# A change to a kernel

A Trainium2 kernel in raw Bass. Each change is traced through the code before it is run; then its result is given, and at the end why.

## The inputs

The reference program's inputs, by name, type and shape:

~~~text
x: float32 [4, 2048, 512]
ctx_1024: float32 [4, 77, 512]
mask_1x1xSxS2_bk0: bool [1, 1, 2048, 77]
L0_xattn_Wq: float32 [512, 512]
L0_xattn_bq: float32 [512]
L0_xattn_Wk: float32 [512, 512]
L0_xattn_bk: float32 [512]
L0_xattn_Wv: float32 [512, 512]
L0_xattn_bv: float32 [512]
L0_xattn_Wo: float32 [512, 512]
L0_xattn_bo: float32 [512]
L0_ffn_w_gate: float32 [1408, 512]
L0_ffn_w_up: float32 [1408, 512]
L0_ffn_w_down: float32 [512, 1408]
~~~

## The kernel

This version passes the check below. Parts that the changes do not touch are left out, as marked.

~~~python
from collections import namedtuple
from contextlib import ExitStack
import concourse.bass as bass
from concourse import mybir
ALU = mybir.AluOpType
ACT = mybir.ActivationFunctionType
AX_X = mybir.AxisListType.X
F32 = mybir.dt.float32
BF16 = mybir.dt.bfloat16
U32 = mybir.dt.uint32
P = 128
BANK = 512
QUAD = 32
FP4_BLOCK = 16
LN_EPS = 1e-5
SCALE_FLOOR = 1e-12
MASKED = -float(2 ** 60)
EXPONENT_BITS = 0x7F800000
MAGIC = 1.5 * 2 ** 22
TIES_DOWN = 1.0 + 2.0 ** -22
def at_least(eng, sem, value):
    if not isinstance(value, int) or value > 0:
        eng.wait_ge(sem, value)
Job = namedtuple("Job", "name src val mag tot res sc nb gain exponent magic done read")
class Steps:
    def __init__(self, eng, sem):
        self.eng, self.sem, self.count, self.last = eng, sem, 0, None
    def did(self, instruction, signal=None, value=None):
        if signal is None:
            self.count += 1
            signal, value = self.sem, self.count
        instruction.then_inc(signal, 1)
        self.last = signal, value
        return self.last
    def after(self, step=None):
        signal, value = step or self.last
        self.eng.wait_ge(signal, value)
    def restart(self):
        if self.count:
            self.eng.wait_ge(self.sem, self.count)
            self.eng.sem_clear(self.sem)
        self.count, self.last = 0, None
def xattn_fp4_ffn_kernel(nc, x, ctx, mask, wq, bq, wk, bk, wv, bv, wo, bo, w_gate, w_up, w_down, out):
    BATCH, SEQ, D = x.shape
    KEYS = ctx.shape[1]
    INNER = w_gate.shape[0]
    DK = 32
    HEADS = D // DK
    KC = D // P
    IC = INNER // P
    GH = P // DK
    GROUPS = HEADS // GH
    GW = GH * KEYS
    PC = 3
    PW = -(-GW // PC)
    P_OFF = [min(c * PW, GW - PW) for c in range(PC)]
    NPC = GROUPS * PC
    V_BLOCKS = [(c, h, max(c * PW, h * KEYS), min(P_OFF[c] + PW, (h + 1) * KEYS)) for c in range(PC)
                for h in range(GH) if max(c * PW, h * KEYS) < min(P_OFF[c] + PW, (h + 1) * KEYS)]
    TILES = BATCH * SEQ // P
    TPB = SEQ // P
    CHUNKS = 4
    CW = INNER // CHUNKS
    HALF = INNER // 2
    SM_SCALE = float(DK) ** -0.5
    HI, LO = 0, 1
    PRODUCTS = [(HI, HI), (HI, LO), (LO, HI)]
    h_fills = [range(c, min(c + 4, IC)) for c in range(0, IC, 4)]
    H_PARTS = [slice(0, 2 * CW), slice(2 * CW, 3 * CW), slice(3 * CW, INNER)]
# ... lines 70 to 72 left out
    k_scratch = nc.dram_tensor("k_scratch", [BATCH, P, 2 * GROUPS * KEYS], BF16, kind="Internal").ap()
    v_scratch = nc.dram_tensor("v_scratch", [BATCH, KEYS, 2 * D], BF16, kind="Internal").ap()
    with ExitStack() as es:
        def sb(name, shape, dt=F32):
            return es.enter_context(nc.sbuf_tensor(name, shape, dt))
        def sem(name):
            return es.enter_context(nc.semaphore(name))
        bank = [es.enter_context(nc.psum_tensor(f"bank{n}", [P, BANK], F32)) for n in range(8)]
        gate_ps = [bank[0], bank[2]]
        up_ps = [bank[1], bank[3]]
        down_ps = bank[4]
        ring = bank[5:8]
        score_ps = [ring[2], bank[1], ring[0], bank[2]]
        rows_ps = bank[3:5]
        h_ps = [ring[1], bank[0], bank[3]]
        wqT = sb("wqT", [P, 2, KC, D], BF16)
        woT = sb("woT", [P, 2, KC, D], BF16)
        wguT = sb("wguT", [P, 2, 2, KC, INNER], BF16)
        wdT = sb("wdT", [P, 2, IC, D], BF16)
        k_cur = sb("k_cur", [P, 2, GROUPS, GW], BF16)
        v_cur = sb("v_cur", [P, PC, 2, D], BF16)
        ident = sb("ident", [P, P])
        ident_b = sb("ident_b", [P, P], BF16)
        ones_b = sb("ones_b", [3 * QUAD, P], BF16)
        bq3 = sb("bq3", [3 * QUAD, D], BF16)
        bk_col = sb("bk_col", [P, GROUPS])
        bv_col = sb("bv_col", [P, KC])
        bv_rep = sb("bv_rep", [P, 2, KC, P], BF16)
        bo_all = sb("bo_all", [P, D])
        io_room = sb("io_room", [P, 4, D])
        x_in, xb, xn, out_sb = (io_room[:, n, :] for n in range(4))
        t_room = sb("t_room", [P, 4, 2, KC, P], BF16)
        xnT, qT, oT, xqT = (t_room[:, n] for n in range(4))
        mask_raw = sb("mask_raw", [P, KEYS], mask.dtype)
        mask_b = sb("mask_b", [P, KEYS], BF16)
        neg_max = sb("neg_max", [P, HEADS])
        exp_sum = sb("exp_sum", [P, HEADS])
        inv_sum = sb("inv_sum", [P, HEADS])
        probs = sb("probs", [P, HEADS, KEYS])
        ph_room = sb("ph_room", [P, 2 * (NPC + IC) * P], BF16)
        pT = ph_room[:, 0:2 * NPC * P].rearrange("p (s c t) -> p s c t", s=2, c=NPC)
        hT = ph_room[:, 2 * NPC * P:].rearrange("p (s k t) -> p s k t", s=2, k=IC)
        x1_new = sb("x1_new", [P, D])
        x1_cur = sb("x1_cur", [P, D])
        ln = [[sb(f"ln{n}_{what}", [P, w]) for what, w in
               (("stats", 6), ("mean_var", 2), ("var_eps", 1), ("rstd", 1), ("shift", 1))] for n in range(2)]
        (ln1_stats_sb, ln1_mean_var, ln1_var_eps, ln1_rstd_sb, ln1_shift), \
            (ln2_stats_sb, ln2_mean_var, ln2_var_eps, ln2_rstd_sb, ln2_shift) = ([t[:] for t in tensors] for tensors in ln)
        minus_half = sb("minus_half", [P, 1])
        eps = sb("eps", [P, 1])
        q_room = sb("q_room", [P, 5, D])
        xn2, xv, xm, xs, xq = (q_room[:, n, :] for n in range(5))
        x_sc = sb("x_sc", [P, 4, D // FP4_BLOCK])
        tanh_g = sb("tanh_g", [P, 2, CW])
        silu2 = sb("silu2", [P, 2, CW])
        h_room = sb("h_room", [P, 5 * INNER])
        h2, hv, hm, hs, hq = (h_room[:, n * INNER:(n + 1) * INNER] for n in range(5))
# ... lines 130 to 135 left out
            ends.append(ends[-1] + size)
        wkT_room, wvT_room, c_room, k_room, v_room, wq_room = (spare[:, a:b] for a, b in zip(ends, ends[1:]))
        wkT, wvT = (t.rearrange("p (s n k) -> p s n k", s=2, n=KC) for t in (wkT_room, wvT_room))
        ctxT = c_room.rearrange("p (s c w) -> p s c w", s=2, c=KC)
        k_all = k_room.rearrange("p (b s g k) -> p b s g k", b=BATCH, s=2, g=GROUPS)
        v_all = v_room[0:KEYS].rearrange("p (b s d) -> p b s d", b=BATCH, s=2)
        attn_raw = [t.rearrange("p (n k) -> p n k", n=KC) for t in (
            q_room[:, 0:4, :].rearrange("p n k -> p (n k)"),
            t_room[:].rearrange("p a b c d -> p (a b c d)").bitcast(F32),
            wq_room.bitcast(F32), ph_room[:, 0:w_size].bitcast(F32))]
        wo_bv = q_room[:, 4, :]
        b_rows = x1_new[0:3 * QUAD, :]
        b_part = x1_cur[0:3 * QUAD, 0:D // 2].bitcast(BF16)
        ctx_raw = io_room[0:KEYS, :, :]
        assert BATCH == 4 and ends[-1] <= 4 * KC * INNER
        (wk_loaded, ctx_loaded, wv_loaded, wq_loaded, wo_loaded, bias_loaded, bo_loaded, w_loaded,
         kv_stored, kv_loaded, x_loaded, mask_loaded, out_stored) = (sem(n) for n in (
             "wk_loaded ctx_loaded wv_loaded wq_loaded wo_loaded bias_loaded bo_loaded w_loaded "
             "kv_stored kv_loaded x_loaded mask_loaded out_stored").split())
        (consts_done, biases_done, prep_ps, prep_hi, prep_lo,
         bk_ready, w_exp, w_relu, w_magic, w_sum, w_sub, w_read, w_quant, w_ps, w_hi, w_lo) = (sem(n) for n in (
             "consts_done biases_done prep_ps prep_hi prep_lo "
             "bk_ready w_exp w_relu w_magic w_sum w_sub w_read w_quant w_ps w_hi w_lo").split())
        (mask_ready, xb_ready, ln1_stats, ln1_rstd, xn_ready, xnT_ps, xnT_hi, xnT_lo, q_ps, qT_hi, qT_lo,
         s_ps, s_max, exp_done, p_ready, pT_ps, pT_hi, pT_lo, oT_ps, oT_hi, oT_lo, o_ps, x1_done, x1_kept,
         ln2_stats, ln2_rstd, xn2_ready, xq_exp, xq_magic, xq_ready, xqT_ps, xqT_hi, xqT_lo) = (
             sem(n) for n in (
                 "mask_ready xb_ready ln1_stats ln1_rstd xn_ready xnT_ps xnT_hi xnT_lo q_ps qT_hi qT_lo "
                 "s_ps s_max exp_done p_ready pT_ps pT_hi pT_lo oT_ps oT_hi oT_lo o_ps x1_done x1_kept "
                 "ln2_stats ln2_rstd xn2_ready xq_exp xq_magic xq_ready xqT_ps xqT_hi xqT_lo").split())
        (gu_ps, tanh_done, h_done, hq_exp, h_relu, h_whole, ha_sum, ha_sub, ha_ready, hb_ready, hq_magic, hq_ready,
         hT_ps, hT_hi, hT_lo, down_done, out_ready, dve_step, pool_step) = (sem(n) for n in (
             "gu_ps tanh_done h_done hq_exp h_relu h_whole ha_sum ha_sub ha_ready hb_ready hq_magic hq_ready "
             "hT_ps hT_hi hT_lo down_done out_ready dve_step pool_step").split())
        def weight_fills(which, dst):
            return [("weight", (which, dst, kc)) for kc in range(KC)]
        attention_fills = [weight_fills(0, wkT), [("ctx", kc) for kc in range(KC)], weight_fills(1, wvT),
                           [("keys", g) for g in range(GROUPS)], weight_fills(2, wqT),
                           [("values", b) for b in range(BATCH)], weight_fills(3, woT), []]
        def down_fills(i):
            return [("down", (i, m)) for m in range(len(h_fills))] if i >= 0 else []
        plan = []
        for i in range(KC):
            plan += [("quant", i), *attention_fills[2 * i], ("round", i), *down_fills(i - 1),
                     *attention_fills[2 * i + 1]]
        plan += [("bias", None), *down_fills(KC - 1)]
        fills = [entry for entry in plan if entry[0] not in ("quant", "round")]
        def filled(group):
            return fills.index(attention_fills[group][-1]) + 1
        WK, CTX, WV, KEYS_DONE, WQ, VALUES_DONE, WO = (filled(g) for g in range(7))
        fill_scale = [SM_SCALE, 1.0, 1.0, 1.0]
        raw_sems = [wk_loaded, wv_loaded, wq_loaded, wo_loaded]
        WEAVE = (("norm", "xnT", "qT", "max"), ("norm", "pT", "xnT", "norm2"))
        WOVEN = sum(len(points) for points in WEAVE)
        def four(t):
            return t.rearrange("p (k t) -> p k t", k=KC)
        def blocks(t):
            return t.rearrange("p (b k) -> p b k", k=FP4_BLOCK)
        def spread(sc, row, nb):
            return sc[:, row, 0:nb].unsqueeze(2).to_broadcast([P, nb, FP4_BLOCK])
        def tiles(eng, step, gate_up, weights_end):
            rows = iter(range(1, WOVEN + 1))
            for points, (a, n) in zip(WEAVE, ((None, 0), (0, 1))):
                step(None, a, n, lambda point: gate_up(next(rows)) if point in points else None)
            with eng.Fori(WOVEN + 1, IC) as i:
                gate_up(i)
            weights_end()
            step(0, 1, 2)
            with eng.Fori(1, TILES - 2) as i:
                step(i, i + 1, i + 2)
            step(TILES - 2, TILES - 1, None)
            step(TILES - 1, None, None)
        block = es.enter_context(nc.Block())
        @block.sync
        def _(sp):
            def down_rows(i):
                at_least(sp, w_read, 2 * i)
                sp.dma_start(raw[:], w_down[i * P:(i + 1) * P, :]).then_inc(w_loaded, 16)
            def load_keys_and_values(b):
                for h in range(GH):
                    q = slice(h * DK, (h + 1) * DK)
                    sp.dma_start(k_cur[q, :, :, h * KEYS:(h + 1) * KEYS].rearrange("p s g k -> p (s g) k"),
                                 k_scratch[bass.ds(b, 1), q].rearrange("a p (n k) -> (a p) n k", k=KEYS))\
                        .then_inc(kv_loaded, 16)
                for c, h, first, end in V_BLOCKS:
                    row = first - P_OFF[c]
                    sp.dma_start(v_cur[row:row + end - first, c].rearrange("p s (g h d) -> p (s g) h d", h=GH, d=DK)[:, :, h],
                                 v_scratch[bass.ds(b, 1), first - h * KEYS:end - h * KEYS].rearrange(
                                     "a k (n h d) -> (a k) n h d", h=GH, d=DK)[:, :, h]).then_inc(kv_loaded, 16)
            down_rows(0)
            sp.dma_start(attn_raw[0], wk.rearrange("(n p) k -> p n k", p=P)).then_inc(wk_loaded, 16)
            sp.dma_start(ctx_raw, ctx.rearrange("b k d -> k b d")).then_inc(ctx_loaded, 16)
            sp.dma_start(attn_raw[1], wv.rearrange("(n p) k -> p n k", p=P)).then_inc(wv_loaded, 16)
            down_rows(1)
            sp.dma_start(attn_raw[2], wq.rearrange("(n p) k -> p n k", p=P)).then_inc(wq_loaded, 16)
            sp.dma_start(attn_raw[3], wo.rearrange("(n p) k -> p n k", p=P)).then_inc(wo_loaded, 16)
            sp.dma_start(bo_all[:], bo.rearrange("(a d) -> a d", a=1).to_broadcast([P, D])).then_inc(bo_loaded, 16)
            down_rows(2)
            sp.wait_ge(prep_lo, KEYS_DONE)
            sp.dma_start(k_scratch.rearrange("b p w -> p b w"), k_all.rearrange("p b s g k -> p b (s g k)")).then_inc(kv_stored, 16)
            down_rows(3)
            sp.wait_ge(prep_lo, VALUES_DONE)
            sp.dma_start(v_scratch.rearrange("b p w -> p b w"), v_all.rearrange("p b s d -> p b (s d)")).then_inc(kv_stored, 16)
            def gate_up_rows(i):
                sp.wait_ge(w_read, 2 * i + 2 * KC)
                sp.dma_start(raw[:, 0:D], w_gate[bass.ds(i * P, P), :]).then_inc(w_loaded, 16)
                sp.dma_start(raw[:, D:2 * D], w_up[bass.ds(i * P, P), :]).then_inc(w_loaded, 16)
            gate_up_rows(0)
            sp.dma_start(x_in, x_t[0]).then_inc(x_loaded, 16)
            sp.wait_ge(consts_done, 1)
            sp.wait_ge(kv_stored, 32)
            load_keys_and_values(0)
            sp.wait_ge(kv_loaded, 16 * (GH + len(V_BLOCKS)))
            sp.dma_start(mask_raw[:], mask_t[0]).then_inc(mask_loaded, 16)
            def tile_waits(t):
                sp.wait_ge(xn_ready, t)
                sp.wait_ge(xb_ready, t)
            def tile_rows(t):
                sp.dma_start(x_in, x_t[bass.ds(t, 1)].rearrange("a p d -> (a p) d")).then_inc(x_loaded, 16)
            def mask_rows(pos):
                sp.dma_start(mask_raw[:], mask_t[bass.ds(pos, 1)].rearrange("a p k -> (a p) k")).then_inc(mask_loaded, 16)
            def tile_and_mask(t, pos):
                tile_waits(t)
                sp.wait_ge(mask_ready, t)
                tile_rows(t)
                mask_rows(pos)
            for i in range(1, WOVEN + 1):
                gate_up_rows(i)
                if i == len(WEAVE[0]):
                    tile_and_mask(1, 1)
            with sp.Fori(WOVEN + 1, IC) as i:
                gate_up_rows(i)
            def batch_tiles(b, first):
                with sp.Fori(first, TPB) as j:
                    tile_and_mask(b * TPB + j, j)
            def next_batch(b):
                tile_waits(b * TPB)
                tile_rows(b * TPB)
                sp.wait_ge(oT_ps, b * TPB)
                load_keys_and_values(b)
                sp.wait_ge(kv_loaded, (b + 1) * (16 * (GH + len(V_BLOCKS))))
                sp.wait_ge(mask_ready, b * TPB)
                sp.dma_start(mask_raw[:], mask_t[0]).then_inc(mask_loaded, 16)
            batch_tiles(0, 2)
            with sp.Fori(1, BATCH) as b:
                next_batch(b)
                batch_tiles(b, 1)
        @block.gpsimd
        def _(pool):
            own = Steps(pool, pool_step)
            own.did(pool.memset(ident[:], 0.0))
            own.did(pool.memset(k_cur[:].rearrange("p s g w -> p (s g w)").bitcast(U32), 0))
            own.did(pool.memset(v_cur[:].rearrange("p c s d -> p (c s d)").bitcast(U32), 0))
            own.did(pool.memset(bq3[:], 0.0))
            own.did(pool.memset(ones_b[:], 1.0))
            own.did(pool.memset(minus_half[:], -0.5))
            own.did(pool.memset(eps[:], LN_EPS))
            own.after()
            own.did(pool.affine_select(out=ident[:], in_=ident[:], compare_op=ALU.not_equal, fill=1.0, base=0,
                                       pattern=[[-1, P]], channel_multiplier=1))
            own.after()
            own.did(pool.tensor_copy(ident_b[:], ident[:]), consts_done, 1)
            own.restart()
            def split_bq(part):
                row = slice(QUAD * part, QUAD * part + 1)
                for _ in range(part):
                    own.did(pool.tensor_copy(b_part[row, :], b_rows[row, :]))
                    own.after()
                    own.did(pool.tensor_tensor(b_rows[row, :], b_rows[row, :], b_part[row, :], ALU.subtract))
                    own.after()
                own.did(pool.tensor_copy(bq3[row, :], b_rows[row, :]))
                own.after()
            def split_bv():
                own.did(pool.tensor_copy(bv_rep[:, HI], bv_col[:].unsqueeze(2).to_broadcast([P, KC, P])))
                own.after()
                own.did(pool.tensor_tensor(bv_rep[:, LO], bv_col[:].unsqueeze(2).to_broadcast([P, KC, P]),
                                           bv_rep[:, HI], ALU.subtract), biases_done, 1)
            def weight_end(half, width, at, *hq_free):
                cols = slice(half * width, (half + 1) * width)
                pool.wait_ge(w_sum, at)
                own.did(pool.tensor_tensor(hs[:, cols], hm[:, cols], hs[:, cols], ALU.subtract), w_sub, at)
                own.after()
                if hq_free:
                    pool.wait_ge(*hq_free)
                own.did(pool.tensor_tensor(blocks(hq[:, cols]), blocks(hs[:, cols]),
                                           spread(h_sc[:, half], 2, width // FP4_BLOCK), ALU.mult), w_quant, at)
# ... lines 322 to 336 left out
            def gate_up(i):
                for half in range(2):
                    weight_end(half, D, 2 * i + 2 * KC + half + 1, w_ps, 2 * i - 1 + half)
            def rsqrt(mean_var, var_eps, rstd, shift, done, value):
                own.did(pool.tensor_tensor(var_eps, mean_var[:, 1:2], eps[:], ALU.add))
                own.after()
                own.did(pool.tensor_tensor(rstd, var_eps, minus_half[:], ALU.pow))
                own.after()
                own.did(pool.tensor_scalar(shift, mean_var[:, 0:1], rstd, -1.0, ALU.mult, ALU.mult), done, value)
            def step(f, a, n, weave=lambda point: None):
                if n is not None:
                    pool.wait_ge(ln1_stats, n + 1)
                    rsqrt(ln1_mean_var, ln1_var_eps, ln1_rstd_sb, ln1_shift, ln1_rstd, n + 1)
                weave("norm")
                weave("pT")
                weave("xnT")
                if f is not None:
                    cols = H_PARTS[0]
# ... lines 355 to 369 left out
                if n is not None:
                    if a is None:
                        pool.wait_ge(prep_lo, len(fills))
                    at_least(pool, x1_done, n)
                    own.did(pool.tensor_tensor(xb, x_in, bo_all[:], ALU.add), xb_ready, n + 1)
                weave("qT")
                weave("max")
# ... lines 377 to 379 left out
        def _(pe):
            pe.wait_ge(consts_done, 1)
            waited = set()
            def split_product(dst, left, right, first=True, last=True):
                for n, (i, j) in enumerate(PRODUCTS):
                    ins = pe.matmul(dst, left(i), right(j), start=first and n == 0,
                                    stop=last and n == len(PRODUCTS) - 1)
                return ins
            for n, (kind, what) in enumerate(fills):
                ps = bank[n % 8]
                at_least(pe, prep_lo, n - 7)
                if kind == "weight":
                    which, _, kc = what
# ... lines 393 to 395 left out
                    for r in range(KC):
                        ins = pe.transpose(ps[:, r * P:(r + 1) * P],
                                           attn_raw[which][:, r, kc * P:(kc + 1) * P], ident[:])
                elif kind == "ctx":
                    if what == 0:
                        pe.wait_ge(ctx_loaded, 16)
                    for b in range(BATCH):
                        ins = pe.transpose(ps[:, b * KEYS:(b + 1) * KEYS],
                                           ctx_raw[:, b, what * P:(what + 1) * P], ident[0:KEYS, 0:KEYS])
                elif kind == "keys":
                    if what == 0:
# ... lines 407 to 418 left out
                elif kind == "down":
                    i, m = what
                    pe.wait_ge(w_quant, 2 * i + (1 if m == 0 else 2))
                    for c, k in enumerate(h_fills[m]):
                        ins = pe.transpose(ps[:, c * P:(c + 1) * P], hq[:, k * P:(k + 1) * P], ident[:])
                else:
                    pe.wait_ge(prep_lo, WO)
# ... lines 426 to 429 left out
                ins.then_inc(prep_ps, 1)
            pe.wait_ge(prep_lo, len(fills))
            def gate_up(i):
                for half in range(2):
                    pe.wait_ge(w_quant, 2 * i + 2 * KC + half + 1)
                    at_least(pe, w_lo, 2 * i + half - 1)
                    for kc in range(KC):
                        ins = pe.transpose(rows_ps[half][:, kc * P:(kc + 1) * P],
                                           hq[:, half * D + kc * P:half * D + (kc + 1) * P], ident[:])
                    ins.then_inc(w_ps, 1)
            def weights_end():
                pe.wait_ge(w_lo, 2 * IC)
            gate_up(0)
            def step(f, a, n, weave=lambda point: None):
                def gate_up_chunk(c):
                    at_least(pe, h_done, f * CHUNKS + (c - 1))
                    cols = slice(c * CW, (c + 1) * CW)
                    for kc in range(KC):
                        for i, j in PRODUCTS:
                            for which, ps in ((0, gate_ps[c % 2]), (1, up_ps[c % 2])):
                                ins = pe.matmul(ps[:, 0:CW], xqT[:, i, kc, :], wguT[:, which, j, kc, cols],
                                                start=(kc == 0 and i == j), stop=(kc == KC - 1 and i == LO))
                    ins.then_inc(gu_ps, 1)
                def h_transposes(m):
                    for c, k in enumerate(h_fills[m]):
                        ins = pe.transpose(h_ps[m][:, c * P:(c + 1) * P], hq[:, k * P:(k + 1) * P], ident[:])
                    ins.then_inc(hT_ps, 1)
                def down_part(m, part=slice(None)):
                    pe.wait_ge(hT_lo, f * 3 + (m + 1))
                    for k in h_fills[m][part]:
                        ins = split_product(down_ps[:], lambda s: hT[:, s, k, :], lambda s: wdT[:, s, k, :],
                                            k == 0, k == IC - 1)
                    return ins
# ... lines 463 to 466 left out
                    gate_up_chunk(0)
                if a is not None:
                    pe.wait_ge(p_ready, a + 1)
                    flat = probs[:].rearrange("p h k -> p (h k)")
                    for m in range(PC):
                        for u in range(4):
                            g, c = divmod(4 * m + u, PC)
                            col = g * GW + P_OFF[c]
                            ins = pe.transpose(ring[m][0:PW, u * P:(u + 1) * P], flat[:, col:col + PW],
                                               ident[:])
                        ins.then_inc(pT_ps, 1)
                    weave("norm")
                if f is not None:
                    gate_up_chunk(1)
                if a is not None:
                    pe.wait_ge(pT_lo, a * 3 + 3)
                    for g in range(GROUPS):
                        for c in range(PC):
                            ins = split_product(ring[0][:, g * P:(g + 1) * P],
                                                lambda s: v_cur[0:PW, c, s, g * P:(g + 1) * P],
                                                lambda s: pT[0:PW, s, g * PC + c, :], c == 0, c == PC - 1)
                    ins.then_inc(oT_ps, 1)
                if n is not None:
                    pe.wait_ge(xn_ready, n + 1)
                    for kc in range(KC):
                        ins = pe.transpose(ring[1][:, kc * P:(kc + 1) * P], xn[:, kc * P:(kc + 1) * P], ident[:])
                    ins.then_inc(xnT_ps, 1)
                    weave("norm" if a is None else "pT")
                if f is not None:
                    gate_up_chunk(2)
                if a is not None:
                    pe.wait_ge(oT_lo, a + 1)
                    for kc in range(KC):
                        ins = split_product(ring[2][:], lambda s: oT[:, s, kc, :], lambda s: woT[:, s, kc, :],
                                            kc == 0, kc == KC - 1)
                    ins.then_inc(o_ps, 1)
                    weave("xnT")
                if f is not None:
                    at_least(pe, out_ready, f)
                    gate_up_chunk(3)
                if n is not None:
                    pe.wait_ge(xnT_lo, n + 1)
                if f is not None:
                    pe.wait_ge(ha_ready, f + 1)
                    h_transposes(0)
                if n is not None:
                    for g in range(GROUPS):
                        dst = ring[0][:, g * P:(g + 1) * P]
                        for kc in range(KC):
                            split_product(dst, lambda s: wqT[:, s, kc, g * P:(g + 1) * P],
                                          lambda s: xnT[:, s, kc, :], kc == 0, False)
                        ins = pe.matmul(dst, bq3[:, g * P:(g + 1) * P], ones_b[:], start=False, stop=True)
                    ins.then_inc(q_ps, 1)
                    weave("xnT" if a is None else "norm2")
                if f is not None:
                    down_part(0)
                    pe.wait_ge(hb_ready, f + 1)
                    h_transposes(1)
                if n is not None:
                    pe.wait_ge(qT_lo, n + 1)
                    pe.wait_ge(mask_ready, n + 1)
                    if a is not None:
                        pe.wait_ge(x1_done, a + 1)
                    if f is not None:
                        pe.wait_ge(h_done, f * CHUNKS + 4)
# ... lines 532 to 544 left out
                if a is not None:
                    pe.wait_ge(xq_ready, a + 1)
                    for kc in range(KC):
                        ins = pe.transpose(ring[1][:, kc * P:(kc + 1) * P], xq[:, kc * P:(kc + 1) * P], ident[:])
                    ins.then_inc(xqT_ps, 1)
                if f is not None:
# ... lines 551 to 553 left out
        def _(act):
# ... lines 555 to 559 left out
            def magic(dst, ready, ready_at, done):
                act.wait_ge(ready, ready_at)
                act.activation(dst, dst, ACT.Relu, bias=-MAGIC, scale=MAGIC).then_inc(done, 1)
            def whole_magic(half, width, at):
                term = hm[:, half * width:(half + 1) * width]
                magic(term, w_exp, at, w_relu)
                act.wait_ge(w_relu, at)
                act.activation(term, term, ACT.Identity, bias=MAGIC).then_inc(w_magic, 1)
            n = 0
            for kind, what in plan:
# ... lines 570 to 577 left out
                if kind == "weight":
                    which, dst, kc = what
                    ins = act.activation(dst[:, HI, kc, :], ps[:], ACT.Copy, scale=fill_scale[which])
                elif kind == "ctx":
                    ins = act.copy(ctxT[:, HI, what], ps[:, 0:BATCH * KEYS])
                elif kind == "keys":
                    if what == 0:
                        act.wait_ge(bk_ready, 1)
                    ins = act.activation(k_all[:, :, HI, what, :],
                                         ps[:, 0:BATCH * KEYS].rearrange("p (b k) -> p b k", b=BATCH),
                                         ACT.Identity, bias=bk_col[:, what:what + 1])
                elif kind == "values":
                    ins = act.copy(v_all[:, what, HI], ps[0:KEYS, :])
                elif kind == "down":
                    i, m = what
                    ks = h_fills[m]
                    ins = act.copy(wdT[:, HI, ks.start:ks.stop, i * P:(i + 1) * P],
                                   ps[:, 0:len(ks) * P].rearrange("p (k n) -> p k n", k=len(ks)))
                else:
                    ins = act.copy(wo_bv, ps[:])
                ins.then_inc(prep_hi, 1)
                n += 1
            def gate_up_high(i, half):
                act.wait_ge(w_ps, 2 * i + half + 1)
                act.copy(wguT[:, half, HI, :, bass.ds(i * P, P)],
                         rows_ps[half][:].rearrange("p (k n) -> p k n", k=KC)).then_inc(w_hi, 1)
            def gate_up(i, first=False):
                if not first:
                    gate_up_high(i - 1, 0)
                for half in range(2):
                    whole_magic(half, D, 2 * i + 2 * KC + half + 1)
                if not first:
                    gate_up_high(i - 1, 1)
            act.wait_ge(kv_stored, 32)
            def weights_end():
                gate_up_high(IC - 1, 0)
                gate_up_high(IC - 1, 1)
            gate_up(0, first=True)
            def step(f, a, n, weave=lambda point: None):
                def tanh_chunk(c):
                    act.wait_ge(gu_ps, f * CHUNKS + (c + 1))
                    act.activation(tanh_g[:, c % 2, :], gate_ps[c % 2][:, 0:CW], ACT.Tanh, scale=0.5)\
                       .then_inc(tanh_done, 1)
                def h_high(m):
                    act.wait_ge(hT_ps, f * 3 + (m + 1))
                    ks = h_fills[m]
                    act.copy(hT[:, HI, ks.start:ks.stop, :],
                             h_ps[m][:, 0:len(ks) * P].rearrange("p (k n) -> p k n", k=len(ks))).then_inc(hT_hi, 1)
                def h_magic(part):
                    magic(hm[:, H_PARTS[part]], hq_exp, f * 3 + (part + 1), h_relu)
                def h_whole_magic(part):
                    act.wait_ge(h_relu, f * 2 + (part + 1))
                    term = hm[:, H_PARTS[part]]
                    act.activation(term, term, ACT.Identity, bias=MAGIC).then_inc(h_whole, 1)
                def exponentials(g):
                    act.wait_ge(s_max, n * GROUPS + (g + 1))
                    for h in range(g * GH, (g + 1) * GH):
                        c = (h - g * GH) * KEYS
                        ins = act.activation(probs[:, h, :], score_ps[g][:, c:c + KEYS], ACT.Exp,
                                             bias=neg_max[:, h:h + 1], accum_out=exp_sum[:, h:h + 1])
                    ins.then_inc(exp_done, 1)
                if f is not None:
                    at_least(act, out_ready, f)
                    act.copy(x1_cur[:], x1_new[:]).then_inc(x1_kept, 1)
                    tanh_chunk(0)
                    if not isinstance(f, int) or f > 0:
                        act.dma_start(out_t[bass.ds(f - 1, 1)].rearrange("a p d -> (a p) d"), out_sb)\
                           .then_inc(out_stored, 16)
                if n is not None:
                    act.wait_ge(ln1_rstd, n + 1)
                    act.activation(xn, x_in, ACT.Identity, bias=ln1_shift, scale=ln1_rstd_sb)\
                       .then_inc(xn_ready, 1)
                    weave("norm")
                if a is not None:
                    for m in range(PC):
                        act.wait_ge(pT_ps, a * 3 + (m + 1))
                        act.copy(pT[0:PW, HI, 4 * m:4 * m + 4, :],
                                 ring[m][0:PW, :].rearrange("p (c t) -> p c t", c=4)).then_inc(pT_hi, 1)
                    weave("pT")
                if f is not None:
                    tanh_chunk(1)
                if a is not None:
                    act.wait_ge(oT_ps, a + 1)
                    act.copy(oT[:, HI], four(ring[0][:])).then_inc(oT_hi, 1)
                if n is not None:
                    act.wait_ge(xnT_ps, n + 1)
                    act.copy(xnT[:, HI], four(ring[1][:])).then_inc(xnT_hi, 1)
                    weave("xnT")
                if f is not None:
                    h_magic(0)
                    tanh_chunk(2)
                    h_whole_magic(0)
                    tanh_chunk(3)
                if a is not None:
                    act.wait_ge(ln2_rstd, a + 1)
                    act.activation(xn2, x1_new[:], ACT.Identity, bias=ln2_shift, scale=ln2_rstd_sb)\
                       .then_inc(xn2_ready, 1)
                    weave("norm2")
                if f is not None:
                    h_high(0)
                    h_magic(1)
                    h_whole_magic(1)
                if n is not None:
                    act.wait_ge(mask_loaded, n * 16 + 16)
                    at_least(act, s_ps, n * GROUPS)
                    act.activation(mask_b[:], mask_raw[:], ACT.Identity, bias=MASKED, scale=-MASKED)\
                       .then_inc(mask_ready, 1)
                if n is not None:
                    act.wait_ge(q_ps, n + 1)
                    act.copy(qT[:, HI], four(ring[0][:])).then_inc(qT_hi, 1)
                    weave("qT")
                if f is not None:
# ... lines 690 to 699 left out
                if a is not None:
                    act.wait_ge(xqT_ps, a + 1)
                    act.copy(xqT[:, HI], four(ring[1][:])).then_inc(xqT_hi, 1)
                if n is not None:
                    exponentials(2)
# ... lines 705 to 711 left out
        def _(dve):
            own = Steps(dve, dve_step)
            def low(dst, ps, high, signal, value):
                return own.did(dve.tensor_tensor(dst, ps, high, ALU.subtract), signal, value)
            marks = {}
            def step_of(job, instruction, signal=()):
                marks[job.name] = own.did(instruction, *signal)
            def top(job, source=None):
                if source:
                    dve.wait_ge(*source)
                step_of(job, dve.tensor_reduce(job.sc[:, 0, 0:job.nb], blocks(job.src), AX_X, ALU.max,
                                               apply_absolute_value=True))
            def scale(job):
                own.after(marks[job.name])
                step_of(job, dve.tensor_scalar(job.sc[:, 1, 0:job.nb], job.sc[:, 0, 0:job.nb], TIES_DOWN / 6.0,
                                               job.gain * SCALE_FLOOR, ALU.mult, ALU.max))
            def result_scale(job):
                own.did(dve.tensor_scalar(job.sc[:, 2, 0:job.nb], job.sc[:, 0, 0:job.nb], -1.0 / (6.0 * job.gain),
                                          -SCALE_FLOOR, ALU.mult, ALU.min))
            def inverse(job):
                own.after(marks[job.name])
                step_of(job, dve.reciprocal(job.sc[:, 3, 0:job.nb], job.sc[:, 1, 0:job.nb]))
            def divide(job):
                own.after(marks[job.name])
                step_of(job, dve.tensor_tensor(blocks(job.val), blocks(job.src), spread(job.sc, 3, job.nb), ALU.mult),
                        job.read)
            def power(job):
                own.after(marks[job.name])
                step_of(job, dve.tensor_scalar(job.mag.bitcast(U32), job.val.bitcast(U32), EXPONENT_BITS, None,
                                               ALU.bitwise_and), job.exponent)
            def add(job):
                dve.wait_ge(*job.magic)
                step_of(job, dve.scalar_tensor_tensor(job.tot, job.mag, MAGIC, job.val, ALU.add, ALU.add))
            def subtract(job):
                own.after(marks[job.name])
                step_of(job, dve.scalar_tensor_tensor(job.tot, job.mag, MAGIC, job.tot, ALU.add, ALU.subtract))
            def rescale(job, subtracted=None):
                if subtracted:
                    dve.wait_ge(*subtracted)
                else:
                    own.after(marks[job.name])
                step_of(job, dve.tensor_tensor(blocks(job.res), blocks(job.tot), spread(job.sc, 2, job.nb), ALU.mult),
                        job.done)
            def h_room_job(name, src, cols, gain, exponent, magic, done, read=()):
                part = [t[:, cols] for t in (src, hv, hm, hs, hq)]
                return Job(name, *part, h_sc[:, name], (cols.stop - cols.start) // FP4_BLOCK, gain,
                           exponent, magic, done, read)
            def weight_jobs(width, before):
                return [h_room_job(s, raw, slice(s * width, (s + 1) * width), 1.0,
                                   *((sem, before + (s + 1)) for sem in (w_exp, w_magic, w_sum, w_read)))
                        for s in range(2)]
            def weight_start(jobs, before):
                at_least(dve, w_sum, before)
                for step in (top, scale, inverse):
                    for job in jobs:
                        step(job)
                for job in jobs:
                    divide(job)
                    at_least(dve, w_sub, before - 1 + job.name)
                    power(job)
            def weight_sum(job, before):
                at_least(dve, w_quant, before - 1 + job.name)
                result_scale(job)
                dve.wait_ge(*job.magic)
                own.did(dve.tensor_tensor(job.tot, job.mag, job.val, ALU.add), *job.done)
            n = 0
            for kind, what in plan:
# ... lines 779 to 791 left out
                if kind == "weight":
                    which, dst, kc = what
                    own.did(dve.scalar_tensor_tensor(dst[:, LO, kc, :], ps[:], fill_scale[which], dst[:, HI, kc, :],
                                                     ALU.mult, ALU.subtract), prep_lo, n + 1)
                elif kind == "ctx":
                    low(ctxT[:, LO, what], ps[:, 0:BATCH * KEYS], ctxT[:, HI, what], prep_lo, n + 1)
                elif kind == "keys":
                    own.did(dve.scalar_tensor_tensor(
                        k_all[:, :, LO, what, :], ps[:, 0:BATCH * KEYS].rearrange("p (b k) -> p b k", b=BATCH),
                        bk_col[:, what:what + 1], k_all[:, :, HI, what, :], ALU.add, ALU.subtract), prep_lo, n + 1)
                elif kind == "values":
                    low(v_all[:, what, LO], ps[0:KEYS, :], v_all[:, what, HI], prep_lo, n + 1)
                elif kind == "down":
                    i, m = what
                    ks, cols = h_fills[m], slice(i * P, (i + 1) * P)
                    low(wdT[:, LO, ks.start:ks.stop, cols],
                        ps[:, 0:len(ks) * P].rearrange("p (k n) -> p k n", k=len(ks)),
                        wdT[:, HI, ks.start:ks.stop, cols], prep_lo, n + 1)
                else:
                    dve.wait_ge(bo_loaded, 16)
# ... lines 812 to 814 left out
            def gate_up_low(i, half):
                dve.wait_ge(w_hi, 2 * i + half + 1)
                cols = bass.ds(i * P, P)
                low(wguT[:, half, LO, :, cols], rows_ps[half][:].rearrange("p (k n) -> p k n", k=KC),
                    wguT[:, half, HI, :, cols], w_lo, 2 * i + half + 1)
            def gate_up(i, first=False):
                dve.wait_ge(w_loaded, 32 * i + 16 * KC + 32)
                before = 2 * i + 2 * KC
                jobs = weight_jobs(D, before)
                weight_start(jobs, before)
                if not first:
                    gate_up_low(i - 1, 0)
                weight_sum(jobs[0], before)
                weight_sum(jobs[1], before)
                if not first:
                    gate_up_low(i - 1, 1)
                own.restart()
            def weights_end():
                gate_up_low(IC - 1, 0)
                gate_up_low(IC - 1, 1)
                own.restart()
            gate_up(0, first=True)
            def step(f, a, n, weave=lambda point: None):
# ... lines 838 to 846 left out
                def first_part_sum():
                    dve.wait_ge(h_whole, f * 2 + 1)
                    own.did(dve.tensor_tensor(ha.tot, ha.mag, ha.val, ALU.add), ha_sum, f + 1)
                def h_chunk(c):
                    dve.wait_ge(tanh_done, f * CHUNKS + (c + 1))
                    m = own.did(dve.scalar_tensor_tensor(silu2[:, c % 2, :], tanh_g[:, c % 2, :], 1.0,
                                                         gate_ps[c % 2][:, 0:CW], ALU.add, ALU.mult))
                    own.after(m)
                    own.did(dve.tensor_tensor(h2[:, c * CW:(c + 1) * CW], silu2[:, c % 2, :],
                                              up_ps[c % 2][:, 0:CW], ALU.mult), h_done, f * CHUNKS + (c + 1))
                def h_low(m):
                    dve.wait_ge(hT_hi, f * 3 + (m + 1))
                    ks = h_fills[m]
                    low(hT[:, LO, ks.start:ks.stop, :],
                        h_ps[m][:, 0:len(ks) * P].rearrange("p (k n) -> p k n", k=len(ks)),
                        hT[:, HI, ks.start:ks.stop, :], hT_lo, f * 3 + (m + 1))
                def maximum(g):
                    dve.wait_ge(s_ps, n * GROUPS + (g + 1))
                    own.did(dve.tensor_reduce(neg_max[:, g * GH:(g + 1) * GH],
                                              score_ps[g][:, 0:GW].rearrange("p (h k) -> p h k", h=GH),
                                              AX_X, ALU.max, negate=True), s_max, n * GROUPS + (g + 1))
                def first_norm():
                    dve.wait_ge(x_loaded, n * 16 + 16)
                    own.did(dve.bn_stats(ln1_stats_sb, x_in))
                    own.after()
                    own.did(dve.bn_aggr(ln1_mean_var, ln1_stats_sb), ln1_stats, n + 1)
                def probabilities_low():
                    for m in range(PC):
                        dve.wait_ge(pT_hi, a * 3 + (m + 1))
                        low(pT[0:PW, LO, 4 * m:4 * m + 4, :],
                            ring[m][0:PW, :].rearrange("p (c t) -> p c t", c=4),
                            pT[0:PW, HI, 4 * m:4 * m + 4, :], pT_lo, a * 3 + (m + 1))
                def four_low(dst, ps, high_done, low_done, tile):
                    dve.wait_ge(high_done, tile + 1)
                    low(dst[:, LO], four(ps[:]), dst[:, HI], low_done, tile + 1)
                def residual():
                    dve.wait_ge(o_ps, a + 1)
                    at_least(dve, x1_kept, a)
                    dve.wait_ge(xb_ready, a + 1)
                    own.did(dve.tensor_tensor(x1_new[:], ring[2][:], xb, ALU.add), x1_done, a + 1)
                def second_stats():
                    dve.wait_ge(x1_done, a + 1)
                    marks["norm"] = own.did(dve.bn_stats(ln2_stats_sb, x1_new[:]))
                def second_mean_var():
                    own.after(marks["norm"])
                    own.did(dve.bn_aggr(ln2_mean_var, ln2_stats_sb), ln2_stats, a + 1)
                def h_written(chunks):
                    return (h_done, f * CHUNKS + chunks) if f is not None else None
                def run(tile, operation, *args):
                    if tile is not None:
                        operation(*args)
                run(n, first_norm)
                weave("norm")
                run(f, h_chunk, 0)
                run(a, probabilities_low)
                weave("pT")
                run(f, h_chunk, 1)
                run(f, top, ha, h_written(2))
                run(f, scale, ha)
                run(f, result_scale, ha)
                run(f, inverse, ha)
                run(a, four_low, oT, ring[0], oT_hi, oT_lo, a)
                run(f, divide, ha)
                run(f, power, ha)
                run(n, four_low, xnT, ring[1], xnT_hi, xnT_lo, n)
                weave("xnT")
                run(f, h_chunk, 2)
                run(f, first_part_sum)
                run(f, top, hb, h_written(3))
                run(a, residual)
                run(f, scale, hb)
                run(f, result_scale, hb)
                run(f, inverse, hb)
                run(a, second_stats)
                run(f, divide, hb)
                run(a, second_mean_var)
                weave("norm2")
                run(f, rescale, ha, (ha_sub, f + 1) if f is not None else None)
                run(f, power, hb)
                run(f, h_chunk, 3)
                run(a, top, xj, (xn2_ready, a + 1) if a is not None else None)
                run(f, h_low, 0)
                run(f, top, hc, h_written(4))
                run(a, scale, xj)
                run(a, inverse, xj)
                run(f, scale, hc)
                run(f, result_scale, hc)
                run(f, inverse, hc)
                run(a, result_scale, xj)
                run(f, divide, hc)
                run(n, four_low, qT, ring[0], qT_hi, qT_lo, n)
                weave("qT")
                run(f, power, hc)
# ... lines 940 to 953 left out
                weave("max")
                run(a, four_low, xqT, ring[1], xqT_hi, xqT_lo, a)
                if f is not None:
                    dve.wait_ge(down_done, f + 1)
                    dve.wait_ge(x1_kept, f + 1)
                    at_least(dve, out_stored, f * 16)
                    own.did(dve.tensor_tensor(out_sb, down_ps[:], x1_cur[:], ALU.add), out_ready, f + 1)
                if n is not None:
# ... lines 962 to 969 left out
_INS = ['x', 'ctx_1024', 'mask_1x1xSxS2_bk0', 'L0_xattn_Wq', 'L0_xattn_bq', 'L0_xattn_Wk', 'L0_xattn_bk',
        'L0_xattn_Wv', 'L0_xattn_bv', 'L0_xattn_Wo', 'L0_xattn_bo', 'L0_ffn_w_gate', 'L0_ffn_w_up', 'L0_ffn_w_down']
_OUTS = [((4, 2048, 512), 'float32')]
def kernel(**inputs):
# ... lines 974 to 979 left out
    for name in _INS:
        a = _np.ascontiguousarray(inputs[name])
        arrays[f"in_{name}_dram"] = a
        args.append(nc.dram_tensor(f"in_{name}_dram", a.shape, _mybir.dt.from_np(a.dtype), kind="ExternalInput").ap())
    for i, (shape, dtype) in enumerate(_OUTS):
        dt = _mybir.dt.from_np(_np.dtype(dtype))
        args.append(nc.dram_tensor(f"out_{i}_dram", shape, dt, kind="ExternalOutput").ap())
    xattn_fp4_ffn_kernel(nc, *args)
    r = _run(nc, [arrays], core_ids=[0])
    got = tuple(r.results[0][f"out_{i}_dram"] for i in range(len(_OUTS)))
    return got[0]
~~~

## The check

Each version is built for the chip and then run in the instruction-level simulator with its race detector on. The run must end, and the outputs must be finite and agree with the reference within bounds. A version can fail by a data race, a semaphore race, a deadlock, NaN or inf, wrong values, a read of memory that it has not written, or a refusal by the build. The simulator fills memory that was never written with NaN and refuses most reads of bytes that still belong to an earlier tile.

## Change 1, to the kernel above

~~~diff
--- before.py
+++ after.py
@@ -103,6 +103,7 @@
         x_in, xb, xn, out_sb = (io_room[:, n, :] for n in range(4))
         t_room = sb("t_room", [P, 4, 2, KC, P], BF16)
         xnT, qT, oT, xqT = (t_room[:, n] for n in range(4))
+        xn_halves = sb("xn_halves", [P, 2, D], BF16)
         mask_raw = sb("mask_raw", [P, KEYS], mask.dtype)
         mask_b = sb("mask_b", [P, KEYS], BF16)
         neg_max = sb("neg_max", [P, HEADS])
@@ -156,11 +157,11 @@
          bk_ready, w_exp, w_relu, w_magic, w_sum, w_sub, w_read, w_quant, w_ps, w_hi, w_lo) = (sem(n) for n in (
              "consts_done biases_done prep_ps prep_hi prep_lo "
              "bk_ready w_exp w_relu w_magic w_sum w_sub w_read w_quant w_ps w_hi w_lo").split())
-        (mask_ready, xb_ready, ln1_stats, ln1_rstd, xn_ready, xnT_ps, xnT_hi, xnT_lo, q_ps, qT_hi, qT_lo,
+        (mask_ready, xb_ready, ln1_stats, ln1_rstd, xn_ready, xn_hi, xn_lo, xnT_loaded, transposes_begun, q_ps, qT_hi, qT_lo,
          s_ps, s_max, exp_done, p_ready, pT_ps, pT_hi, pT_lo, oT_ps, oT_hi, oT_lo, o_ps, x1_done, x1_kept,
          ln2_stats, ln2_rstd, xn2_ready, xq_exp, xq_magic, xq_ready, xqT_ps, xqT_hi, xqT_lo) = (
              sem(n) for n in (
-                 "mask_ready xb_ready ln1_stats ln1_rstd xn_ready xnT_ps xnT_hi xnT_lo q_ps qT_hi qT_lo "
+                 "mask_ready xb_ready ln1_stats ln1_rstd xn_ready xn_hi xn_lo xnT_loaded transposes_begun q_ps qT_hi qT_lo "
                  "s_ps s_max exp_done p_ready pT_ps pT_hi pT_lo oT_ps oT_hi oT_lo o_ps x1_done x1_kept "
                  "ln2_stats ln2_rstd xn2_ready xq_exp xq_magic xq_ready xqT_ps xqT_hi xqT_lo").split())
         (gu_ps, tanh_done, h_done, hq_exp, h_relu, h_whole, ha_sum, ha_sub, ha_ready, hb_ready, hq_magic, hq_ready,
@@ -247,6 +248,11 @@
             load_keys_and_values(0)
             sp.wait_ge(kv_loaded, 16 * (GH + len(V_BLOCKS)))
             sp.dma_start(mask_raw[:], mask_t[0]).then_inc(mask_loaded, 16)
+            def transposed_halves(t):
+                sp.wait_ge(xn_lo, t + 1)
+                sp.sem_inc(transposes_begun, 1)
+                sp.dma_start_transpose(xnT.rearrange("p s k t -> p (s k) t"),
+                                       xn_halves[:].rearrange("p s d -> p (s d)")).then_inc(xnT_loaded, 16)
             def tile_waits(t):
                 sp.wait_ge(xn_ready, t)
                 sp.wait_ge(xb_ready, t)
@@ -254,15 +260,20 @@
                 sp.dma_start(x_in, x_t[bass.ds(t, 1)].rearrange("a p d -> (a p) d")).then_inc(x_loaded, 16)
             def mask_rows(pos):
                 sp.dma_start(mask_raw[:], mask_t[bass.ds(pos, 1)].rearrange("a p k -> (a p) k")).then_inc(mask_loaded, 16)
-            def tile_and_mask(t, pos):
+            def tile_rows_and_mask(t, pos):
                 tile_waits(t)
                 sp.wait_ge(mask_ready, t)
                 tile_rows(t)
                 mask_rows(pos)
+            def tile_and_mask(t, pos):
+                tile_rows_and_mask(t, pos)
+                transposed_halves(t)
             for i in range(1, WOVEN + 1):
                 gate_up_rows(i)
                 if i == len(WEAVE[0]):
-                    tile_and_mask(1, 1)
+                    tile_rows_and_mask(1, 1)
+                if i in (1, len(WEAVE[0]) + 1):
+                    transposed_halves(i // len(WEAVE[0]))
             with sp.Fori(WOVEN + 1, IC) as i:
                 gate_up_rows(i)
             def batch_tiles(b, first):
@@ -271,6 +282,7 @@
             def next_batch(b):
                 tile_waits(b * TPB)
                 tile_rows(b * TPB)
+                transposed_halves(b * TPB)
                 sp.wait_ge(oT_ps, b * TPB)
                 load_keys_and_values(b)
                 sp.wait_ge(kv_loaded, (b + 1) * (16 * (GH + len(V_BLOCKS))))
@@ -487,10 +499,6 @@
                                                 lambda s: pT[0:PW, s, g * PC + c, :], c == 0, c == PC - 1)
                     ins.then_inc(oT_ps, 1)
                 if n is not None:
-                    pe.wait_ge(xn_ready, n + 1)
-                    for kc in range(KC):
-                        ins = pe.transpose(ring[1][:, kc * P:(kc + 1) * P], xn[:, kc * P:(kc + 1) * P], ident[:])
-                    ins.then_inc(xnT_ps, 1)
                     weave("norm" if a is None else "pT")
                 if f is not None:
                     gate_up_chunk(2)
@@ -505,7 +513,7 @@
                     at_least(pe, out_ready, f)
                     gate_up_chunk(3)
                 if n is not None:
-                    pe.wait_ge(xnT_lo, n + 1)
+                    pe.wait_ge(xnT_loaded, n * 16 + 16)
                 if f is not None:
                     pe.wait_ge(ha_ready, f + 1)
                     h_transposes(0)
@@ -647,6 +655,9 @@
                     act.wait_ge(ln1_rstd, n + 1)
                     act.activation(xn, x_in, ACT.Identity, bias=ln1_shift, scale=ln1_rstd_sb)\
                        .then_inc(xn_ready, 1)
+                    at_least(act, xnT_loaded, n * 16)
+                    act.wait_ge(xn_ready, n + 1)
+                    act.copy(xn_halves[:, HI], xn).then_inc(xn_hi, 1)
                     weave("norm")
                 if a is not None:
                     for m in range(PC):
@@ -660,8 +671,6 @@
                     act.wait_ge(oT_ps, a + 1)
                     act.copy(oT[:, HI], four(ring[0][:])).then_inc(oT_hi, 1)
                 if n is not None:
-                    act.wait_ge(xnT_ps, n + 1)
-                    act.copy(xnT[:, HI], four(ring[1][:])).then_inc(xnT_hi, 1)
                     weave("xnT")
                 if f is not None:
                     h_magic(0)
@@ -890,6 +899,9 @@
                 def second_mean_var():
                     own.after(marks["norm"])
                     own.did(dve.bn_aggr(ln2_mean_var, ln2_stats_sb), ln2_stats, a + 1)
+                def xn_low():
+                    dve.wait_ge(xn_hi, n + 1)
+                    low(xn_halves[:, LO], xn, xn_halves[:, HI], xn_lo, n + 1)
                 def h_written(chunks):
                     return (h_done, f * CHUNKS + chunks) if f is not None else None
                 def run(tile, operation, *args):
@@ -908,7 +920,7 @@
                 run(a, four_low, oT, ring[0], oT_hi, oT_lo, a)
                 run(f, divide, ha)
                 run(f, power, ha)
-                run(n, four_low, xnT, ring[1], xnT_hi, xnT_lo, n)
+                run(n, xn_low)
                 weave("xnT")
                 run(f, h_chunk, 2)
                 run(f, first_part_sum)
~~~

### Trace

**Step 1. Hunks in order.**
- New buffer `xn_halves`, [P, 2, D] BF16, which is 2 KiB per partition at D = 512.
- Semaphores `xnT_ps`, `xnT_hi` and `xnT_lo` go. `xn_hi`, `xn_lo`, `xnT_loaded` and `transposes_begun` come.
- SP gains `transposed_halves(t)`: a wait on `xn_lo`, a `sem_inc`, and a transposing DMA from `xn_halves` into `xnT`.
- SP's `tile_and_mask` is split. The woven loop calls `tile_rows_and_mask(1, 1)` at i = 4 and `transposed_halves` at i = 1 and i = 5.
- `next_batch` gains `transposed_halves(b * TPB)` after `tile_rows`.
- PE loses four transposes into `ring[1]`, and its wait becomes `xnT_loaded`, n·16 + 16.
- ACT gains a copy of `xn` into `xn_halves[:, HI]` and loses the copy into `xnT[:, HI]`.
- DVE gains `xn_low`, at the place of the old `four_low` for `xnT`.

**Step 2. Are the new operands legal?** The transpose is issued from SP, on 2-byte data, with 128 partitions, into SBUF. The Trainium skill's DMA page requires a HWDGE queue, a 2-byte dtype, a partition dimension that is a multiple of 16, and an SBUF destination. These four hold. The source free size is 2·512 = 1024 and the destination view is [128, 8, 128], eight blocks of 128, so the element counts agree. All printed transposes come from the one SP queue, so the two-stream hazard does not arise. The exact shape checks of `dma_start_transpose` are not printed. The ACT copy casts F32 to BF16 in SBUF, and the DVE subtract has SBUF inputs both starting at partition 0. The growth is 2 KiB; the total cannot be formed because lines 130 to 135 of the kernel are left out.

**Step 3. Who writes `xn_halves` before the DMA reads it?** HI is written by ACT, which signals `xn_hi` at n + 1. LO is written by DVE after `dve.wait_ge(xn_hi, n + 1)`, which signals `xn_lo` at n + 1. SP waits `xn_lo` at t + 1, so both halves are complete. ACT's copy waits `xn_ready` at n + 1, so it reads the finished `xn`.

**Step 4. Can the next tile overwrite bytes still being read?** For `xn_halves`, `at_least(act, xnT_loaded, n * 16)` stands before the HI copy, and LO follows through `xn_hi`. For `xn`, the overwriting activation of tile n + 1 stands before that wait. However, ACT passed `act.wait_ge(q_ps, n + 1)` in the previous step. PE raised that value only after `pe.wait_ge(xnT_loaded, n * 16 + 16)`, which follows `xn_lo`. DVE's read is therefore over. For `xnT`, DVE waited `qT_hi` for the previous tile before its next `xn_low`, and `qT_hi` follows `q_ps`, the completion of PE's reads. Each of these overwrites is ordered.

**Step 5. `ring[1]` after the removed transposes.** The remaining users in a step are pT part 1, `h_ps[0]` and xqT. PE waits `pT_lo` at a·3 + 3 before going on to `h_transposes(0)`, so the bank has been drained. Removing `xnT_lo` frees nothing that another printed user of the bank relied on.

**Step 6. First woven step, `step(None, None, 0)`.** The rows run 1 norm, 2 xnT, 3 qT, 4 max. SP issues `gate_up_rows(0)`, then at i = 1 `gate_up_rows(1)`, waiting for `w_read` at 2 + 8 = 10, which DVE's `gate_up(0)` supplies. SP then stops at `xn_lo` ≥ 1. DVE does `first_norm`, `weave("norm")` as `gate_up(1)`, whose rows are already requested, then skips "pT" because it is not among the points. It reaches `xn_low` and raises `xn_lo` to 1. SP transposes and goes on to `gate_up_rows(2)`, which `weave("xnT")` needs only after `xn_low`. The placement at i = 1 fits this step: exactly one woven row precedes `xn_low`.

**Step 7. Second woven step, `step(None, 0, 1)`.** The points are ("norm", "pT", "xnT", "norm2"), so the rows are 5, 6, 7, 8. On SP, i = 4 requests row 4 and loads tile 1. At i = 5 it requests row 5, and since `len(WEAVE[0]) + 1` is 5 it calls `transposed_halves(5 // 4)` = `transposed_halves(1)`. That waits for `xn_lo` ≥ 2 before row 6 is requested.

The question is how many rows DVE consumes before its second `xn_low`. The printed order is:
- `run(n, first_norm)`, then `weave("norm")`: row 5.
- `run(a, probabilities_low)`, then `weave("pT")`: row 6.
- `run(a, four_low, oT, ...)`, then `run(n, xn_low)`.

Two rows come first, against the one that step 6 had.

**Step 8. The numbers at that point.** DVE's `gate_up(6)` opens with `dve.wait_ge(w_loaded, 32 * i + 16 * KC + 32)` = 192 + 64 + 32 = 288. SP has issued four `down_rows`, 64 in all, and gate/up rows 0 to 5, 6·32 = 192. The total is 256. No other printed instruction increments `w_loaded`. The last 32 come from `gate_up_rows(6)`, which is behind SP's wait for `xn_lo` ≥ 2. `xn_lo` gets its second increment from `xn_low`, which is behind DVE's wait for 288.

Could anything pass the blockage? Both waits stand in program order on their own engine's stream, and the PSUM page calls VectorE's queue strict FIFO, so `xn_low` cannot overtake the wait. SP's later DMA sits after its own wait. PE and ACT reach row 6 at "pT" too, and they need `w_quant` and `w_exp` values that derive from DVE. The cycle SP → DVE → SP is closed on every schedule.

**Step 9. Remaining places.** In the steady state no weave exists, and `tile_and_mask` requests tile t before waiting `xn_lo` at t + 1. In `next_batch` the row load also precedes the transpose, and the key and value loads follow it. `transposes_begun` has no printed waiter, so it can hold nobody up. DVE's `tiles` call and parts of `step` are left out, but the `tiles` helper and the weave points are printed.

**Step 10. Weighing.** Data ordering around `xnT`, `xn` and `xn_halves` holds. A builder refusal of the transposing DMA or of `sem_inc` is possible but has no printed support. The certain fault is the wait for `xn_lo` ≥ 2 placed ahead of row 6, while DVE needs row 6 before it can raise `xn_lo` to 2. The forecast is that the run stops in the second woven step, with SP and DVE each waiting on the other.

Verdict before the run: it deadlocks (chance of passing: 4 in 100).

### Result

The version deadlocked.

~~~text
DeadlockException: Deadlock detected!
simulate(): machine quiescent with 18 timeline(s) still parked — deadlock:
  core 0 I-1060: parked on SemWait { wait: SyncWait { sync_type: semaphore, id: 125, ant_name: Some("w_quant"), wait_mode: sem_ge_imm, wait_value: Some(21), wait_reg: None }, receive_overhead_ns: 12 }
  core 0 I-111: parked on SemWait { wait: SyncWait { sync_type: semaphore, id: 135, ant_name: Some("xn_lo"), wait_mode: sem_ge_imm, wait_value: Some(2), wait_reg: None }, receive_overhead_ns: 0 }
  core 0 I-2451: parked on SemWait { wait: SyncWait { sync_type: semaphore, id: 119, ant_name: Some("w_exp"), wait_mode: sem_ge_imm, wait_value: Some(21), wait_reg: None }, receive_overhead_ns: 8 }
[cut]
~~~

## Trying a fix

Steps 7 and 8 found this fault: I-111 is SP's wait for `xn_lo` 2, while PE's `w_quant` 21 and ACT's `w_exp` 21 both equal 2·6 + 8 + 1, row 6. The second woven transpose must follow row 6's request.

~~~diff
--- before.py
+++ after.py
@@ -273,5 +273,5 @@
                 if i == len(WEAVE[0]):
                     tile_rows_and_mask(1, 1)
-                if i in (1, len(WEAVE[0]) + 1):
+                if i in (1, len(WEAVE[0]) + 2):
                     transposed_halves(i // len(WEAVE[0]))
             with sp.Fori(WOVEN + 1, IC) as i:
~~~

SP now requests row 6 after `w_read` reaches 20, which row 5 supplies. `w_loaded` reaches 288, DVE passes its wait and raises `xn_lo` to 2, and 6 // 4 still names tile 1. Row 7 is needed only after `xn_low`. No buffer or count is added. The remaining risk is a hidden fault: the transposed block layout of `xnT`, whose values no completed run has yet confirmed, or a race in the later tiles. Chance of passing: 86 in 100.

The patched version passed the check.

The run confirms the call's place at i = 6: the build, the race detector and the value bounds all pass, which also covers the block layout of `xnT` that the forecast doubted. The patched version was not run on a chip. The patch cures the fault and gives up no part of the change. It tests the hunks only together, and `transposes_begun` still has no printed waiter. The other printed calls of `transposed_halves` need no mending.

## Why change 1 failed

The deciding rule comes from the code: on each of the two engines the wait stands ahead of the instruction that would satisfy the other engine's wait. Before the change, the woven transposes went through PE, ACT and DVE. SP's loop of `gate_up_rows` held no wait for `xn_lo`. Row 6 waited there on DVE only for `w_read` 20, which row 5 supplies, so it did not stand behind a result that DVE gives only after row 6. A chip would hang too (not run).

The trace in hindsight. Steps 6 to 8 decided it and hold on recounting: one row comes before the first `xn_low` and two before the second. The result settles step 10's doubt: the build accepted the transposing DMA and `sem_inc`, and the patched version keeps both. Step 2's space total and step 9's `tiles` call rested on left-out lines; neither carried the verdict.

To carry over. When a blocking wait is added to a DMA-issuing queue that also feeds other loads, count for each unrolled step how many of those loads the signalling engine consumes before its signal, since woven steps may differ (here one row, then two).
